# A change to a kernel

A Trainium2 kernel in raw Bass for eight cores. Each change is traced through the code before it is run; then its result is given, and at the end why.

## The inputs

From the reference program:

~~~python
kernel_name = 'mk_seq_preln_d1_jaxref_1024_d74f6b'
def setup_inputs(seed: int = 0):
    np.random.seed(seed)
    _w = jnp.asarray
    def _L0_attn_setup():
        import math
        import jax, jax.numpy as jnp
        import numpy as np
        HEADS = 16
        REL_WINDOW = 128
        key = jax.random.key(seed)
        k1, k2, k3, k4, k5 = jax.random.split(key, 5)
        b, s, d = (2, 2048, 1024)
        hd = d // HEADS
        R = 2 * REL_WINDOW + 1
        return {'x': jax.random.normal(k1, (b, s, d), dtype=jnp.float32), 'Wqkv': jax.random.normal(k2, (3 * d, d), dtype=jnp.float32) * (1.0 / math.sqrt(d)), 'bqkv': jax.random.normal(k3, (3 * d,), dtype=jnp.float32) * 0.02, 'Wr': jax.random.normal(k4, (R, hd), dtype=jnp.float32) * (1.0 / math.sqrt(hd)), 'br': jax.random.normal(k5, (R,), dtype=jnp.float32) * 0.02}
    _L0_attn_in = _L0_attn_setup()
    def _L0_ffn_setup():
        import jax, jax.numpy as jnp
        import numpy as np
        H_DIM, E_DIM = (1024, 512)
        N_SHARED, N_ROUTED, TOP_K = (2, 16, 4)
        B, S = (4, 2048)
        key = jax.random.key(seed)
        ks = jax.random.split(key, 6)
        sc = 1.0 / np.sqrt(H_DIM)
        ec = 1.0 / np.sqrt(E_DIM)
        return {'x': jax.random.normal(ks[0], (B, S, H_DIM), dtype=jnp.float32), 'shared_up': jax.random.uniform(ks[1], (N_SHARED, E_DIM, H_DIM), jnp.float32, -sc, sc), 'shared_down': jax.random.uniform(ks[2], (N_SHARED, H_DIM, E_DIM), jnp.float32, -ec, ec), 'routed_up': jax.random.uniform(ks[3], (N_ROUTED, E_DIM, H_DIM), jnp.float32, -sc, sc), 'routed_down': jax.random.uniform(ks[4], (N_ROUTED, H_DIM, E_DIM), jnp.float32, -ec, ec), 'router_w': jax.random.uniform(ks[5], (N_ROUTED, H_DIM), jnp.float32, -sc, sc)}
    _L0_ffn_in = _L0_ffn_setup()
    _d = {
        "L0_attn_x": _L0_attn_in["x"],
        "L0_attn_Wqkv": _L0_attn_in["Wqkv"],
        "L0_attn_bqkv": _L0_attn_in["bqkv"],
        "L0_attn_Wr": _L0_attn_in["Wr"],
        "L0_attn_br": _L0_attn_in["br"],
        "L0_ffn_shared_up": _L0_ffn_in["shared_up"],
        "L0_ffn_shared_down": _L0_ffn_in["shared_down"],
        "L0_ffn_routed_up": _L0_ffn_in["routed_up"],
        "L0_ffn_routed_down": _L0_ffn_in["routed_down"],
        "L0_ffn_router_w": _L0_ffn_in["router_w"],
    }
    _x0 = _d["L0_attn_x"]
    _d["L0_attn_x"] = jax.random.normal(jax.random.fold_in(jax.random.key(seed), 1), (4, 4096, 1024), dtype=_x0.dtype)
    del _x0
    return _d
~~~

## The kernel

This version passes the check below. Parts that the changes do not touch are left out, as marked.

~~~python
import contextlib
import numpy as np
import ml_dtypes
import concourse.bass as bass
import concourse.mybir as mybir
from concourse.bass_utils import run_bass_kernel_spmd
F32 = mybir.dt.float32
BF16 = mybir.dt.bfloat16
I32 = mybir.dt.int32
U32 = mybir.dt.uint32
AF = mybir.ActivationFunctionType
ALU = mybir.AluOpType
AX = mybir.AxisListType
BF = ml_dtypes.bfloat16
D, S, NQ = 1024, 4096, 2048
NE, ED = 16, 512
EPS = 1e-5
MSLACK = 24.0
ROW = 1060
NTILE = 47
SLOTS = NTILE * 256
SKIP = 1 << 20
GROUPS = [("k", 0), ("k", 1), ("q", 0), ("q", 1), ("k", 2), ("q", 2), ("k", 3), ("q", 3),
          ("k", 4), ("k", 5), ("k", 6), ("k", 7)]
NJ = 8 * len(GROUPS)
def projection_events():
    per_group = [4, 2, 2, 2, 2, 2, 2, 2, 4, 4, 2, 0]
    ev, t = [("T", i) for i in range(4)], 4
# ... lines 29 to 53 left out
ORDER = [chunk_order(b) for b in range(4)]
def band_parts(b, kc):
    out = []
    for qt in range(4 * b, 4 * b + 4):
# ... lines 58 to 67 left out
def build_program():
    nc = bass.Bass("TRN2", target_bir_lowering=False)
    es = contextlib.ExitStack()
    din = lambda n, s, dt=F32: nc.dram_tensor(n, s, dt, kind="ExternalInput")
    x_i = din("x", [S, D])
    wq_i, wk_i, wv_i = din("wq", [128, 8192]), din("wk", [128, 8192]), din("wv", [128, 8192])
    bq_i, bk_i, bv_i = din("bq", [128, 8]), din("bk", [128, 8]), din("bv", [1, D])
    wr_i, br_i = din("wr", [64, 512]), din("br", [1, 512])
# ... lines 76 to 80 left out
    indk_i = din("indk", [34, S], BF16)
# ... lines 82 to 85 left out
    pcol_i = din("pcol", [128, 1])
    tid_i = din("tid", [128, 16], I32)
    slot_i = din("slot0", [256, ROW // 2], I32)
    wall_i = din("wall", [18 * 128, 8192])
# ... lines 90 to 96 stand in the diff
    xd_hbm = nc.dram_tensor("xd_hbm", [SLOTS, ROW // 2], I32)
    wbf_hbm = nc.dram_tensor("wbf_hbm", [NE * 128, 8192], BF16)
    sbt = lambda n, s, dt: es.enter_context(nc.sbuf_tensor(n, s, dt))
    r1 = sbt("r1", [128, 32768], BF16)
# ... lines 101 to 114 stand in the diff
    io48 = sbt("io48_sb", [128, 48], F32)
    io8 = sbt("io8_sb", [128, 8], F32)
    pcol = sbt("pcol_sb", [128, 1], F32)
    tid = sbt("tid_sb", [128, 16], I32)
    wedge = sbt("wedge", [128, 256], BF16)
    selq = sbt("selq_sb", [128, 128], BF16)
    bq = sbt("bq_sb", [128, 8], F32)
    bk8 = sbt("bk8_sb", [128, 8], F32)
    bea = sbt("bea_sb", [32, 1], F32)
    beb = sbt("beb_sb", [32, 1], F32)
    epsc = sbt("epsc", [128, 1], F32)
    bst = sbt("bst", [128, 24], F32)
    mv = sbt("mv", [128, 6], F32)
    sd = sbt("sd", [128, 3], F32)
    kmx = sbt("kmx", [16, 8], F32)
    nsc = sbt("nsc", [32, 16], F32)
    mv2 = sbt("mv2", [128, 32], F32)
    rs2 = sbt("rs2", [128, 16], F32)
    rcp = sbt("rcp", [128, 8], F32)
# ... lines 134 to 139 left out
    BANK = [S0[:, 0:512], S0[:, 512:1024], S1[:, 0:512], S1[:, 512:1024]]
    MA, MB = MISC[:, 0:512], MISC[:, 512:1024]
    MH = [MA, MB]
    def f32v(t, off, n):
        return t[:, off:off + 2 * n].bitcast(F32)
    xn_t = r1
    wk_s, wq_s, wv_s = r2[:, 0:8192], r2[:, 8192:16384], r3
    xin = [f32v(r7, 2048 * i, 1024) for i in range(3)]
    xnb = [r7[:, 6144 + 1024 * i:7168 + 1024 * i] for i in range(2)]
    kst = [r8[:, 512 * i:512 * i + 512] for i in range(4)]
    sq = [r8[:, 2048 + 512 * i:2560 + 512 * i] for i in range(2)]
    vst = [r8[:, 3072 + 1040 * i:4112 + 1040 * i] for i in range(2)]
    bvb = f32v(r8, 5152, 1024)
    wrf = r4[:, 20480:21504].bitcast(F32)
# ... lines 154 to 157 left out
    nq = f32v(r4, 12288, 2048)
    hi = r4[:, 16384:18432]
    lo = r4[:, 18432:20480]
    kp = [[r2[:, p * 8192 + h * 4096:p * 8192 + (h + 1) * 4096] for h in range(2)] for p in range(2)]
# ... lines 162 to 168 stand in the diff
    xrs = r7[:, 9216:10240]
    h_t = [f32v(r1, 2048 * t, 1024) for t in range(16)]
    xt = [r3[:, c * 2048:(c + 1) * 2048] for c in range(4)] + [r8[:, c * 2048:(c + 1) * 2048] for c in range(4)]
    wsh = [r2[:, 0:8192], r2[:, 8192:16384]]
# ... lines 173 to 175 left out
    rf = lambda off, n: f32v(r7, 2 * off, n)
    pr_ = rf(0, 256)
    gt_ = rf(256, 256)
    mk_ = r7[:, 1024:1280]
    mx_ = rf(640, 128)
    ix_ = r7[:, 1536:1792].bitcast(U32)
# ... lines 182 to 186 left out
    pos = r7[:, 2 * 3328:2 * 3392].bitcast(I32)
    te_ = rf(3392, 128)
    oh48 = rf(3600, 768)
    idw = r7[:, 2 * 4368:2 * 4416].bitcast(I32)
    idf = rf(4416, 48)
    ef_ = rf(4480, 48)
    wb = [r1[:, 0:8192], r1[:, 8192:16384], r2[:, 0:8192], r2[:, 8192:16384]]
    yb = [[f32v(r1, 16384 + 4096 * i + 2048 * h, 1024) for h in range(2)] for i in range(2)]
    xd = [r4[:, 2 * ROW * i:2 * ROW * (i + 1)] for i in range(3)]
    xdt = [r7[:, 2048 * i:2048 * (i + 1)] for i in range(2)]
    ac2 = [r3[:, 1024 * i:1024 * (i + 1)] for i in range(2)]
# ... lines 198 to 207 stand in the diff
    kdone = lambda gi: sum(1 for k, _ in GROUPS[:gi] if k == "k")
    qdone = lambda gi: sum(1 for k, _ in GROUPS[:gi] if k == "q")
    RPSTEP = [2, 4, 6, 8, 12, 14, 16, 18]
    EPSTEP = [5, 9]
# ... lines 212 to 215 left out
    rp0 = [s["r0s"], s["r0t"]]
    def wait_pair(E, ch):
        if ch == 0:
            E.wait_ge(s["k0l"], 16 * 8)
        else:
            E.wait_ge(kql[ch % 2], 16 * (8 + 6 * (ch // 2) if ch % 2 else 6 * (ch // 2)))
    def wait_band(E, B):
        if B == 0:
            E.wait_ge(s["b0l"], 32)
        else:
            E.wait_ge(bl[B % 2], 32 * ((B + 1) // 2))
    def wait_rp_store(E, B, g):
        if B == 0:
            E.wait_ge(rp0[g], 16)
        else:
# ... lines 231 to 240 stand in the diff
            E.dma_start(out=dst, in_=src).then_inc(s["cst"], 16)
# ... lines 242 to 261 stand in the diff
                E.wait_ge(s["qkm"], 32 * (B - 1))
# ... lines 263 to 286 stand in the diff
                    band_load(B + 1, g)
            if B >= 29:
                for u in range(4):
                    t = 4 * (B - 29) + u
                    E.wait_ge(s["lxn"], t + 1)
                    E.dma_start(out=xr_hbm.ap()[t * 128:(t + 1) * 128, 0:512], in_=xrs.bitcast(I32)).then_inc(s["xrd"], 16)
        for t in range(12, 16):
            E.wait_ge(s["lxn"], t + 1)
            E.dma_start(out=xr_hbm.ap()[t * 128:(t + 1) * 128, 0:512], in_=xrs.bitcast(I32)).then_inc(s["xrd"], 16)
        E.wait_ge(s["mkv"], 2)
        E.dma_start(out=bass.AP(xr_hbm, 512, [[ROW // 2, 128], [64 * ROW, 16], [1, 18]]),
                    in_=r4[:, 21684:22260].bitcast(I32).rearrange("p (a b) -> p a b", a=16)).then_inc(s["tls"], 16)
        E.wait_ge(s["tls"], 16)
        E.wait_ge(s["xrd"], 16 * 16)
        def out_store(t):
            E.wait_ge(s["dvd"], 2 * t + 2)
            E.dma_start(out=out_d.ap()[t * 128:(t + 1) * 128, :], in_=h_t[t]).then_inc(s["sto"], 16)
# ... lines 304 to 313 left out
        for j in range(NTILE):
            if j >= 3:
                E.wait_ge(s["tm2"], 2 * (j - 2))
                E.wait_ge(s["ggv"], j - 2)
# ... lines 318 to 320 left out
            E.dma_start(out=xd[j % 3].bitcast(I32).rearrange("p (a b) -> p a b", a=2),
                        in_=bass.AP(xd_hbm, b0 * ROW // 2, [[ROW // 2, 128], [64 * ROW, 2], [1, ROW // 2]])).then_inc(xdl[j % 3], 16)
        E.wait_ge(s["sto"], 16 * 16)
        E.wait_ge(s["odz"], 16 * 2)
# ... lines 325 to 354 stand in the diff
        for h in range(2):
            E.dma_start(out=qp[0][h][0:64, :], in_=q_hbm.ap()[0, h * 64:(h + 1) * 64, :]).then_inc(s["k0l"], 16)
            E.dma_start(out=kp[0][h][0:64, :], in_=k_hbm.ap()[0, h * 64:(h + 1) * 64, :]).then_inc(s["k0l"], 16)
            E.dma_start(out=kp[0][h][64:98, :], in_=indk_i.ap()).then_inc(s["k0l"], 16)
        E.wait_ge(s["zax"], 32)
        E.wait_ge(s["auxd"], 2)
        for row, src in ((0, hi), (1, lo)):
            E.dma_start(out=bass.AP(aux_hbm, row * NQ, [[34 * NQ, 16], [1, NQ]]), in_=src[0:16, :]).then_inc(s["axs"], 16)
            E.dma_start(out=bass.AP(aux_hbm, (2 + 16 * row) * NQ, [[34 * NQ, 16], [NQ + 128, 16], [1, 128]]),
                        in_=src[16:32, :].rearrange("p (a b) -> p a b", a=16)).then_inc(s["axs"], 16)
        E.wait_ge(s["axs"], 64)
        for h in range(2):
            E.dma_start(out=qp[0][h][64:98, :], in_=aux_hbm.ap()[h]).then_inc(s["k0l"], 16)
        def v_part(q):
# ... lines 369 to 408 stand in the diff
                        in_=wall_i.ap()[128:256, q * 4096:(q + 1) * 4096]).then_inc(s["w1l"], 16)
        E.wait_ge(s["xdi"], 16 * NTILE)
        E.wait_ge(s["wcs"], 16 * 64)
        E.wait_ge(s["psv"], 1)
        for t in range(16):
            E.wait_ge(rgl[t % 5], 16 * (t // 5 + 1))
            for k in range(4):
                E.indirect_dma_start(out=xd_hbm.ap()[:, :],
                                     out_offset=bass.IndirectOffsetOnAxis(ap=pos[:, 4 * t + k:4 * t + k + 1], axis=0),
                                     in_=ring[t % 5].bitcast(I32), in_offset=None).then_inc(sc[t % 5], 16)
        last_row = E.to_reg(NE * 128 - 1)
        def weights(j):
            l = j % 4
            if j >= 4:
                E.wait_ge(s["dm2"], 2 * (j - 3))
            elif l < 2:
# ... lines 425 to 433 left out
        for j in range(NTILE):
# ... lines 435 to 438 left out
            for half in range(2):
                E.wait_ge(s["yv" if half == 0 else "ya"], j + 1)
                E.indirect_dma_start(out=out_d.ap()[:, :],
                                     out_offset=bass.IndirectOffsetOnAxis(
                                         ap=gid[:, (j % 4) * 2 + half:(j % 4) * 2 + half + 1], axis=0),
                                     in_=yb[j % 2][half], in_offset=None, compute_op=ALU.add).then_inc(sa[j % 2], 16)
    def tensor_program(E):
        def mm(dst, lhsT, rhs, start, stop):
            return E.matmul(dst, lhsT, rhs, start=start, stop=stop, skip_group_check=True)
        E.wait_ge(s["wrm"], 1)
        mm(MB[0:32, :], ones[0:64, 0:32], wrsq[0:64, :], True, True).then_inc(s["wrr"], 1)
        E.wait_ge(s["cst"], 16 * 14)
        for kind, j in events:
            if kind == "T":
                E.wait_ge(s["xnv"], j + 1)
# ... lines 454 to 459 left out
                    op = E.transpose(dst[:, c * 128:(c + 1) * 128], xnb[j % 2][:, c * 128:(c + 1) * 128], iden[:, :])
                op.then_inc(s["tpd"], 1)
            elif kind == "S":
# ... lines 463 to 474 stand in the diff
                gi, fc = divmod(j, 8)
                E.wait_ge(s["sqv"], j + 1)
                if fc == 0:
                    E.wait_ge(s["nrk"], kdone(gi))
                    E.wait_ge(s["nrq"], qdone(gi))
                op = mm(PVt[0:16, 0:512], selq[:, fc * 16:(fc + 1) * 16], sq[j % 2], fc == 0, fc == 7)
                if GROUPS[gi][0] == "q":
                    op = mm(PVt[0:32, 512:1024], wedge[:, fc * 32:(fc + 1) * 32], kst[j % 4], fc == 0, fc == 7)
                op.then_inc(s["nmm"], 1)
        def rp_mm(B, u):
# ... lines 485 to 492 stand in the diff
            for half in range(2):
                for dc in range(8):
                    op = mm(SC[c % 2][:, half * 512:(half + 1) * 512], xn_t[:, dc * 4096 + c * 128:dc * 4096 + (c + 1) * 128],
                            wv_s[:, dc * 1024 + half * 512:dc * 1024 + (half + 1) * 512], dc == 0, dc == 7)
            op.then_inc(s["vmm"], 1)
# ... lines 498 to 502 left out
        E.wait_ge(s["vev"], 32)
        E.wait_ge(s["nrk"], 8)
        E.wait_ge(s["nrq"], 4)
        def epi_mm(B, h):
            E.wait_ge(s["pvc"], B + 1)
            if 2 * B + h:
                E.wait_ge(s["epm"], 2 * B + h)
            if B >= 29:
                E.wait_ge(s["xtv"], 4 * (B - 28))
# ... lines 512 to 514 left out
            op.then_inc(s["otm"], 1)
        def ln_mm(t):
            E.wait_ge(s["lxn"], t + 1)
            E.wait_ge(s["epm"], 2 * (28 + t // 4) + 2)
            if t:
                E.wait_ge(s["xtv"], t)
            dst = MB.bitcast(BF16)
            for c in range(8):
                op = E.transpose(dst[:, c * 128:(c + 1) * 128], xrs[:, c * 128:(c + 1) * 128], iden[:, :])
            op.then_inc(s["ltm"], 1)
        def pv(m):
# ... lines 526 to 537 stand in the diff
            for h in range(2):
                op = mm(PVt[0:65, h * 512:(h + 1) * 512], vp[p][:, kc * 130 + h * 65:kc * 130 + (h + 1) * 65],
                        pt[m % 4][:, h * 512:(h + 1) * 512], i == 0, i == 31)
            op.then_inc(s["pvm"], 1)
        for B in range(32):
            ch, b = divmod(B, 4)
            p = ch % 2
            if b == 0:
                wait_pair(E, ch)
            for i in range(32):
                n, kc = 32 * B + i, ORDER[b][i]
                if n >= 2:
                    E.wait_ge(s["ex"], n - 1)
                parts = band_parts(b, kc)
                for h in range(2):
                    op = mm(SC[n % 2][:, h * 512:(h + 1) * 512], kp[p][h][0:98, kc * 128:(kc + 1) * 128],
                            qp[p][h][0:98, b * 512:(b + 1) * 512], True, not parts)
                if parts:
                    wait_band(E, B)
                    if b in (0, 3):
                        E.wait_ge(s["bov"], 2 * ch + (1 if b == 0 else 2))
# ... lines 559 to 564 left out
                op.then_inc(s["qkm"], 1)
# ... lines 566 to 569 left out
                if i in RPSTEP and B + 1 < 32:
                    if i == RPSTEP[0] and b == 3:
                        wait_pair(E, ch + 1)
# ... lines 573 to 578 left out
        E.wait_ge(s["w0l"], 32)
        E.wait_ge(s["ex"], 1024)
        nu = 0
        def up(b, e):
            E.wait_ge(s["xtv"], 4 * b + 4)
# ... lines 584 to 600 left out
        E.wait_ge(s["xtv"], 16)
        E.wait_ge(s["zax"], 32)
        for t in range(16):
            for c in range(8):
                op = mm(MA[:, t * 16:(t + 1) * 16], xt[c][:, t * 128:(t + 1) * 128], wrt[:, c * 16:(c + 1) * 16],
                        c == 0, c == 7)
        op.then_inc(s["lgm"], 1)
        for b, e in UORD[3:5]:
            up(b, e)
        E.wait_ge(s["mkv"], 1)
        E.wait_ge(s["lgr"], 1)
# ... lines 612 to 618 stand in the diff
        op.then_inc(s["rkm"], 1)
        for b, e in UORD[5:]:
            up(b, e)
        for b in range(4):
            E.wait_ge(s["gl"], udone(b))
            for q in range(4):
                for half in range(2):
                    d = (b * 4 + q) * 2 + half
                    if d >= 2:
                        E.wait_ge(s["dvd"], d - 1)
                    else:
                        E.wait_ge(s["pvc"], 32)
                    for e in range(2):
                        for ec in range(4):
                            op = mm(PVt[:, half * 512:(half + 1) * 512],
                                    act[b][:, (e * 4 + ec) * 512 + q * 128:(e * 4 + ec) * 512 + (q + 1) * 128],
                                    wsh[e][:, 4096 + ec * 1024 + half * 512:4096 + ec * 1024 + (half + 1) * 512],
                                    e == 0 and ec == 0, e == 1 and ec == 3)
                    op.then_inc(s["dm"], 1)
        def turn(j):
            E.wait_ge(xdl[j % 3], 16 * (j // 3 + 1))
            for half in range(2):
                if j:
                    E.wait_ge(s["xdv" if half == 0 else "xda"], j)
                else:
                    E.wait_ge(s["psv"], 1)
                    E.wait_ge(s["epm"], 64)
                    E.wait_ge(s["xtv"], 16)
# ... lines 647 to 650 left out
                op.then_inc(s["tm2"], 1)
        def up2(j):
            E.wait_ge(s["xdv"], j + 1)
            E.wait_ge(s["xda"], j + 1)
            E.wait_ge(wl[j % 4], 16 * (j // 4 + 1))
            for g in range(2):
                if j:
                    E.wait_ge(s["gl2"], 2 * (j - 1) + g + 1)
# ... lines 659 to 664 left out
                op.then_inc(s["um2"], 1)
        def down2(j):
            E.wait_ge(s["gl2"], 2 * j + 2)
            for half in range(2):
                if j:
                    E.wait_ge(s["yv" if half == 0 else "ya"], j)
# ... lines 671 to 673 left out
                for hh in range(2):
                    for ec in range(4):
                        op = mm(dst[:, hh * 512:(hh + 1) * 512], ac2[j % 2][:, ec * 256 + half * 128:ec * 256 + half * 128 + 128],
                                wb[j % 4][:, 4096 + ec * 1024 + hh * 512:4096 + ec * 1024 + (hh + 1) * 512],
                                ec == 0, ec == 3)
                op.then_inc(s["dm2"], 1)
# ... lines 680 to 682 left out
        for j in range(NTILE):
            if j + 1 < NTILE:
                up2(j + 1)
            if j + 2 < NTILE:
                turn(j + 2)
            down2(j)
    def vector_program(E):
        E.memset(ones[:, :], 1.0)
        E.memset(epsc[:, :], EPS)
        for i in range(2):
            E.memset(bass.AP(r8, 3072 + 1040 * i + 64, [[8192, 128], [65, 16], [1, 1]]), 1.0)
# ... lines 694 to 706 stand in the diff
        E.wait_ge(s["wrr"], 1)
        E.reduce_max(nsc[0:32, 0:1], MB[0:32, :], axis=AX.X)
        E.drain().then_inc(s["ini"], 1)
        def stats(t):
            E.wait_ge(xl[t % 3], 16 * (t // 3 + 1))
            if t >= 3:
                E.wait_ge(s["sdd"], t - 2)
            E.bn_stats(bst[:, 0:6], xin[t % 3][:, 0:512])
            E.bn_stats(bst[:, 6:12], xin[t % 3][:, 512:1024])
# ... lines 716 to 718 left out
        def norm(t):
# ... lines 720 to 726 left out
            E.drain().then_inc(s["xnv"], 1)
# ... lines 728 to 732 left out
        for kind, j in events:
            if kind == "T":
# ... lines 735 to 738 left out
            elif kind == "S":
                E.wait_ge(s["kev"], j + 1)
                if j >= 2:
                    E.wait_ge(s["nmm"], j - 1)
                E.tensor_mul(sq[j % 2], kst[j % 4], kst[j % 4]).then_inc(s["sqv"], 1)
            elif j % 8 == 7 and GROUPS[j // 8][0] == "k":
                sl = GROUPS[j // 8][1]
                E.wait_ge(s["nmm"], j + 1)
# ... lines 747 to 757 stand in the diff
                E.wait_ge(vs[c % 2], 16 * (c // 2))
            E.tensor_add(vst[c % 2].rearrange("p (a b) -> p a b", a=16)[:, :, 0:64],
                         SC[c % 2][:, :].rearrange("p (a b) -> p a b", a=16),
                         bvb.rearrange("p (a b) -> p a b", a=16)).then_inc(s["vev"], 1)
# ... lines 762 to 765 left out
            elif c == 1:
# ... lines 767 to 777 left out
            elif c == 2:
                E.tensor_copy(hi[0:32, :], eg[0:32, :])
                E.drain().then_inc(s["auxd"], 1)
            elif c == 3:
# ... lines 782 to 788 stand in the diff
            wait_band(E, B)
            qt, th, col = (0, 0, 0) if B % 4 == 0 else (3, 2, 1)
            for h in range(2):
                o = ((qt * 2) + h) * 384 + th * 128
                op = E.tensor_scalar(band[B % 2][:, o:o + 128], band[B % 2][:, o:o + 128], ovr[:, col:col + 1], None, ALU.mult)
            E.drain().then_inc(s["bov"], 1)
        def pv_copy(B):
            E.wait_ge(s["pvm"], 32 * (B + 1))
            if B:
                E.wait_ge(s["otm"], 2 * B)
            E.tensor_copy(ob[0:65, :], PVt[0:65, :]).then_inc(s["pvc"], 1)
        def epi(B, h):
            ch, b = divmod(B, 4)
            n = 2 * B + h
            E.wait_ge(s["otm"], n + 1)
            src = MB.rearrange("p (a b) -> p a b", a=4)
            rc = rcp[:, 4 * h:4 * h + 4]
            E.reciprocal(rc.rearrange("p (a b) -> p a b", b=1), src[:, :, 64:65])
            E.drain()
            tv = tmp.rearrange("p (a b) -> p a b", a=4)
            E.tensor_mul(tv, src[:, :, 0:64], bass.AP(rcp, 4 * h, [[8, 128], [1, 4], [0, 64]])).then_inc(s["epm"], 1)
            E.drain()
# ... lines 811 to 817 stand in the diff
        def ln_stats(t):
            E.bn_stats(bst[:, 12:18], h_t[t][:, 0:512])
            E.bn_stats(bst[:, 18:24], h_t[t][:, 512:1024])
            E.drain()
            E.bn_aggr(mv2[:, 2 * t:2 * t + 2], bst[:, 12:24])
            E.drain().then_inc(s["st2"], 1)
        def ln_norm(t):
            E.wait_ge(s["rs2"], t + 1 if t < 12 else 13)
            if t:
                E.wait_ge(s["ltm"], t)
                E.wait_ge(s["xrd"], 16 * t)
            E.tensor_scalar(xrs, h_t[t], mv2[:, 2 * t:2 * t + 1], rs2[:, t:t + 1], ALU.subtract,
                            ALU.mult).then_inc(s["lxn"], 1)
        def ln_evict(t):
            E.wait_ge(s["ltm"], t + 1)
            src = MB.bitcast(BF16).rearrange("p (a b) -> p a b", a=8)
            E.tensor_copy(r3[:, :].rearrange("p (a b) -> p a b", a=4)[:, :, t * 128:(t + 1) * 128], src[:, 0:4, :])
            E.tensor_copy(r8[:, :].rearrange("p (a b) -> p a b", a=4)[:, :, t * 128:(t + 1) * 128],
                          src[:, 4:8, :]).then_inc(s["xtv"], 1)
        for B in range(32):
# ... lines 838 to 866 left out
        epi(31, 1)
        for t in range(12, 16):
            ln_stats(t)
        for t in range(12, 16):
# ... lines 871 to 879 stand in the diff
        E.wait_ge(s["lgm"], 1)
        E.reduce_max(rmx.rearrange("p (a b) -> p a b", b=1), v3(MA[:, 0:256], 16), axis=AX.X)
        E.drain()
        E.tensor_sub(v3(pr_, 16), v3(MA[:, 0:256], 16), view(960, [[1, 16], [0, 16]]))
# ... lines 884 to 957 left out
        for d in range(32):
            t, half = divmod(d, 2)
            E.wait_ge(s["dm"], d + 1)
            hv = h_t[t][:, half * 512:(half + 1) * 512]
            E.tensor_add(hv, hv, PVt[:, half * 512:(half + 1) * 512]).then_inc(s["dvd"], 1)
        def gates(j):
            E.wait_ge(xdl[j % 3], 16 * (j // 3 + 1))
            if j >= 4:
                E.wait_ge(sa[(j - 4) % 2], 32 * ((j - 4) // 2 + 1))
                E.wait_ge(s["ya"], j - 3)
# ... lines 968 to 976 left out
            E.drain().then_inc(s["ggv"], 1)
        def turned(j):
            E.wait_ge(s["tm2"], 2 * j + 1)
            if j >= 2:
                E.wait_ge(s["um2"], 2 * (j - 1))
            E.tensor_copy(xdt[j % 2].rearrange("p (a b) -> p a b", a=8)[:, :, 0:128],
                          MA.bitcast(BF16).rearrange("p (a b) -> p a b", a=8)).then_inc(s["xdv"], 1)
# ... lines 984 to 987 left out
        for j in range(NTILE):
# ... lines 989 to 991 left out
            E.wait_ge(s["dm2"], 2 * j + 1)
# ... lines 993 to 996 left out
            E.tensor_scalar(yb[j % 2][0], PVt[:, :], gte[:, 2 * (j % 4):2 * (j % 4) + 1], None, ALU.mult).then_inc(s["yv"], 1)
    def scalar_program(E):
        E.wait_ge(s["ini"], 1)
        def root(t):
            E.wait_ge(s["mvd"], t + 1)
            if t >= 3:
                E.wait_ge(s["xnv"], t - 2)
# ... lines 1004 to 1007 left out
        for kind, j in events:
# ... lines 1009 to 1014 left out
            elif kind == "S":
                gk = GROUPS[j // 8][0]
                E.wait_ge(s["kmm"], j + 1)
                if j >= 4:
                    E.wait_ge(ks[j % 4], 16 * (j // 4))
                    E.wait_ge(s["nmm"], j - 3)
                E.activation(kst[j % 4], BANK[j % 4], AF.Identity, bias=(bk8 if gk == "k" else bq)[:, j % 8:j % 8 + 1],
                             scale=0.125 if gk == "k" else 1.0).then_inc(s["kev"], 1)
            elif j % 8 == 7 and GROUPS[j // 8][0] == "q":
                sl = GROUPS[j // 8][1]
# ... lines 1025 to 1035 left out
        def rstd(t, n):
            E.wait_ge(s["st2"], t + n)
# ... lines 1038 to 1041 left out
            E.activation(r, r, AF.Exp, scale=-0.5).then_inc(s["rs2"], 1)
        for n in range(1024):
            B, i = divmod(n, 32)
            E.wait_ge(s["qkm"], n + 1)
            if n >= 4:
                E.wait_ge(s["pvm"], n - 3)
            E.activation(pt[n % 4], SC[n % 2][:, :], AF.Exp).then_inc(s["ex"], 1)
            if B >= 29 and i in RSSTEP:
                rstd(4 * (B - 29) + RSSTEP.index(i), 1)
        def gelu(b, e):
            for ec in range(4):
                u = 4 * UORD.index((b, e)) + ec
                E.wait_ge(s["um"], u + 1)
                E.activation(act[b][:, (e * 4 + ec) * 512:(e * 4 + ec + 1) * 512], BANK[u % 4], AF.Gelu).then_inc(s["gl"], 1)
# ... lines 1056 to 1063 left out
        def turned(j):
            E.wait_ge(s["tm2"], 2 * j + 2)
            if j >= 2:
                E.wait_ge(s["um2"], 2 * (j - 1))
            E.copy(xdt[j % 2].rearrange("p (a b) -> p a b", a=8)[:, :, 128:256],
                   MB.bitcast(BF16).rearrange("p (a b) -> p a b", a=8)).then_inc(s["xda"], 1)
        def gelu2(j):
            for g in range(2):
                E.wait_ge(s["um2"], 2 * j + g + 1)
                if j >= 2:
                    E.wait_ge(s["dm2"], 2 * (j - 1))
                E.activation(ac2[j % 2][:, g * 512:(g + 1) * 512], S0[:, g * 512:(g + 1) * 512], AF.Gelu).then_inc(s["gl2"], 1)
# ... lines 1076 to 1078 left out
        for j in range(NTILE):
# ... lines 1080 to 1083 left out
            E.wait_ge(s["dm2"], 2 * j + 2)
            E.wait_ge(s["ggv"], j + 1)
# ... lines 1086 to 1089 left out
            E.activation(yb[j % 2][1], S1[:, :], AF.Copy, scale=gte[:, 2 * (j % 4) + 1:2 * (j % 4) + 2]).then_inc(s["ya"], 1)
# ... lines 1091 to 1097 left out
    return nc
_CACHE = {}
def _prep_core_inputs(inputs, c):
    b, qh = c // 2, c % 2
# ... lines 1102 to 1107 stand in the diff
        wr = np.concatenate([np.repeat(Wr[0:1], 128, 0), Wr, np.repeat(Wr[256:257], 127, 0)], axis=0).T
        brp = np.concatenate([np.repeat(br[0:1], 128), br, np.repeat(br[256:257], 127)])[None, :]
        wea, web = np.zeros((128, 256), np.float32), np.zeros((128, 256), np.float32)
        selq = np.zeros((128, 128), BF)
# ... lines 1112 to 1118 left out
        bea, beb = np.zeros((32, 1), np.float32), np.zeros((32, 1), np.float32)
        bea[0:16], bea[16:32], beb[16:32] = br[256], br[0], br[256]
        su, sd = np.asarray(inputs["L0_ffn_shared_up"]), np.asarray(inputs["L0_ffn_shared_down"])
        ru, rd = np.asarray(inputs["L0_ffn_routed_up"]), np.asarray(inputs["L0_ffn_routed_down"])
        up = np.concatenate([su, ru], axis=0).transpose(0, 2, 1).reshape(18, 8, 128, 512)
        dn = np.concatenate([sd, rd], axis=0).transpose(0, 2, 1).reshape(18, 4, 128, 1024)
        wall = np.concatenate([up.transpose(0, 2, 1, 3).reshape(18, 128, 4096),
                               dn.transpose(0, 2, 1, 3).reshape(18, 128, 4096)], axis=2).reshape(18 * 128, 8192)
        wrt = np.asarray(inputs["L0_ffn_router_w"]).T.reshape(8, 128, 16).transpose(1, 0, 2).reshape(128, 128)
        slot = np.zeros((256, ROW), BF)
# ... lines 1129 to 1135 stand in the diff
            bv=np.ascontiguousarray(bqkv[:, 2].reshape(1, 1024)),
            wr=np.ascontiguousarray(wr), br=np.ascontiguousarray(brp.astype(np.float32)),
            wea=wea, web=web, bea=bea, beb=beb, selq=selq,
            iden=np.eye(128, dtype=BF), idenf=np.eye(128, dtype=np.float32),
            utri=np.triu(np.ones((128, 128)), 1).astype(BF), zaux=np.zeros((34, NQ), BF),
            wrt=np.ascontiguousarray(wrt), io16=bcast(np.arange(16)), io48=bcast(np.arange(48)),
            io8=bcast(256 * np.arange(8)), pcol=np.arange(128, dtype=np.float32)[:, None].copy(),
            tid=(np.arange(128)[:, None] + 128 * np.arange(16)[None, :]).astype(np.int32),
            slot0=np.ascontiguousarray(slot).view(np.int32), wall=np.ascontiguousarray(wall))
    indk = np.zeros((34, 32, 128), np.float32)
    indk[0:2] = 1.0
    for t in range(16):
        for kc in range(32):
            if kc < 16:
                left = kc < t - 1
            else:
                left = qh == 1 and not (kc == 31 and t == 0)
# ... lines 1153 to 1173 left out
~~~

## The check

Each version is built for the chip and then run in the instruction-level simulator with its race detector on. The run must end, and the outputs must be finite and agree with the reference within bounds. A version can fail by a data race, a semaphore race, a deadlock, NaN or inf, wrong values, a read of memory that it has not written, or a refusal by the build. The simulator fills memory that was never written with NaN and refuses most reads of bytes that still belong to an earlier tile.

## Change 1, to the kernel above

~~~diff
--- before.py
+++ after.py
@@ -90,7 +90,7 @@
     out_d = nc.dram_tensor("out", [NQ + 256, D], F32, kind="ExternalOutput")
     k_hbm = nc.dram_tensor("k_hbm", [8, 128, S], BF16)
     q_hbm = nc.dram_tensor("q_hbm", [8, 128, NQ], BF16)
-    v_hbm = nc.dram_tensor("v_hbm", [32, 128, 1040], BF16)
+    v_hbm = nc.dram_tensor("v_hbm", [8, 128, 4160], BF16)
     aux_hbm = nc.dram_tensor("aux_hbm", [16, 34, NQ], BF16)
     rp_hbm = nc.dram_tensor("rp_hbm", [2, 8, 128, 512], BF16)
     xr_hbm = nc.dram_tensor("xr_hbm", [NQ, ROW // 2], I32)
@@ -101,14 +101,14 @@
     r2 = sbt("r2", [128, 16384], BF16)
     r3 = sbt("r3", [128, 8192], BF16)
     r4 = sbt("r4", [128, 22656], BF16)
-    r7 = sbt("r7", [128, 10240], BF16)
+    r7 = sbt("r7", [128, 12288], BF16)
     r8 = sbt("r8", [128, 8192], BF16)
     iden = sbt("iden_sb", [128, 128], BF16)
     idenf = sbt("idenf_sb", [128, 128], F32)
     utri = sbt("utri_sb", [128, 128], BF16)
     ones = sbt("ones_sb", [128, 128], BF16)
-    brb = sbt("brb", [128, 388], F32)
-    wrp = sbt("wrp", [128, 388], BF16)
+    brb = sbt("brb", [128, 260], F32)
+    wrp = sbt("wrp", [128, 260], BF16)
     ovr = sbt("ovr_sb", [128, 2], F32)
     wrt = sbt("wrt_sb", [128, 128], BF16)
     io16 = sbt("io16_sb", [128, 16], F32)
@@ -162,7 +162,7 @@
     qp = [[r4[:, p * 4096 + h * 2048:p * 4096 + (h + 1) * 2048] for h in range(2)] for p in range(2)]
     vp = [r4[:, 8192 + p * 4160:8192 + (p + 1) * 4160] for p in range(2)]
     band = [r4[:, 16512 + p * 3072:16512 + (p + 1) * 3072] for p in range(2)]
-    rpst = r7[:, 0:2048]
+    rpst = [r7[:, 0:2048], r7[:, 10240:12288]]
     pt = [r7[:, 2048 + 1024 * i:3072 + 1024 * i] for i in range(4)]
     ob = f32v(r7, 6144, 1024)
     tmp = f32v(r7, 8192, 256)
@@ -198,10 +198,11 @@
     names = ("cst gcs wkl wql wvl zax ini wrm wrr xnv mvd sdd tpd xev kmm kev sqv nmm nrk nrq c1a c1b auxd axs "
              "vmm vev qkm ex pvm pvc otm epm epd rpm rpv bov st2 rs2 lxn ltm xtv xrd hl "
              "um gl dm dvd lgm lgr exr mkv rkm psv sto tls tld xdi wcs w0l w1l odz "
-             "tm2 xda xdv um2 gl2 dm2 ya yv ggv k0l r0s r0t b0l").split()
+             "tm2 xda xdv um2 gl2 dm2 ya yv ggv k0l r0s r0t b0l rpf").split()
     s = {n: es.enter_context(nc.semaphore("s_" + n)) for n in names}
     many = lambda n, k: [es.enter_context(nc.semaphore(f"s_{n}{i}")) for i in range(k)]
     xl, ks, vs, kql, vpl = many("xl", 3), many("ks", 4), many("vs", 2), many("kql", 2), many("vpl", 5)
+    wkp, wqp = many("wkp", 8), many("wqp", 8)
     rps, bl, rgl, sc, xdl, wl, sa = (many("rps", 2), many("bl", 2), many("rgl", 5), many("sc", 5), many("xdl", 3),
                                      many("wl", 4), many("sa", 2))
     events = projection_events()
@@ -231,10 +232,16 @@
             E.wait_ge(rps[g], 16 * B)
     tile_of = lambda j: (j % 4) * 12 + j // 4
     def sync_program(E):
+        def x_load(t):
+            if t >= 3:
+                E.wait_ge(s["xnv"], t - 2)
+            E.dma_start(out=xin[t % 3], in_=x_i.ap()[t * 128:(t + 1) * 128, :]).then_inc(xl[t % 3], 16)
+        for t in range(3):
+            x_load(t)
         for dst, src in ((iden[:, :], iden_i.ap()), (bq[:, :], bq_i.ap()), (bk8[:, :], bk_i.ap()),
                          (selq[:, :], selq_i.ap()), (wef[0], wea_i.ap()), (wef[1], web_i.ap()),
                          (wrf[0:64, :], wr_i.ap()), (bea[:, :], bea_i.ap()), (beb[:, :], beb_i.ap()),
-                         (brb[:, 0:385], bass.AP(br_i, 0, [[0, 128], [1, 385]])),
+                         (brb[:, 0:257], bass.AP(br_i, 128, [[0, 128], [1, 257]])),
                          (brsq[0:32, :], bass.AP(br_i, 0, [[0, 32], [1, 512]])),
                          (bvb, bass.AP(bv_i, 0, [[0, 128], [1, 1024]])),
                          (idenf[:, :], idenf_i.ap()), (ovr[:, :], ovr_i.ap())):
@@ -242,20 +249,26 @@
         for dst, src in ((utri[:, :], utri_i.ap()), (io16[:, :], io16_i.ap()), (io48[:, :], io48_i.ap()),
                          (io8[:, :], io8_i.ap()), (pcol[:, :], pcol_i.ap()), (tid[:, :], tid_i.ap())):
             E.dma_start(out=dst, in_=src).then_inc(s["gcs"], 16)
-        for j in range(NJ):
-            kind, sl = GROUPS[j // 8]
-            E.wait_ge(s["kev"], j + 1)
-            E.dma_start(out=(k_hbm if kind == "k" else q_hbm).ap()[j % 8, :, sl * 512:(sl + 1) * 512],
-                        in_=kst[j % 4]).then_inc(ks[j % 4], 16)
+        x_load(3)
+        x_load(4)
+        for ev, j in events:
+            if ev == "T" and j + 5 < 32:
+                x_load(j + 5)
+            elif ev == "S":
+                kind, sl = GROUPS[j // 8]
+                E.wait_ge(s["kev"], j + 1)
+                E.dma_start(out=(k_hbm if kind == "k" else q_hbm).ap()[j % 8, :, sl * 512:(sl + 1) * 512],
+                            in_=kst[j % 4]).then_inc(ks[j % 4], 16)
         for c in range(32):
             E.wait_ge(s["vev"], c + 1)
-            E.dma_start(out=v_hbm.ap()[c], in_=vst[c % 2]).then_inc(vs[c % 2], 16)
+            E.dma_start(out=bass.AP(v_hbm, c * 130, [[4160, 128], [128 * 4160, 8], [1, 130]]),
+                        in_=vst[c % 2].rearrange("p (a b) -> p a b", a=8)).then_inc(vs[c % 2], 16)
         def rp_store(B, g):
             E.wait_ge(s["rpv"], 8 * B + 4 * g + 4)
             if B >= 2:
                 wait_band(E, B - 2)
             E.dma_start(out=bass.AP(rp_hbm, ((B % 2) * 8 + 4 * g) * 65536, [[512, 128], [65536, 4], [1, 512]]),
-                        in_=rpst.rearrange("p (a b) -> p a b", a=4)).then_inc(rps[g], 16)
+                        in_=rpst[g].rearrange("p (a b) -> p a b", a=4)).then_inc(rps[g], 16)
         def band_load(B, g):
             wait_rp_store(E, B, g)
             if B >= 2:
@@ -263,24 +276,7 @@
             E.dma_start(out=band[B % 2][:, g * 1536:(g + 1) * 1536].rearrange("p (a b) -> p a b", a=4),
                         in_=bass.AP(rp_hbm, ((B % 2) * 8 + 4 * g) * 65536 + 128,
                                     [[511, 128], [65536, 4], [1, 384]])).then_inc(bl[B % 2], 16)
-        def pair_loads(ch):
-            p = ch % 2
-            if ch >= 2:
-                E.wait_ge(s["pvm"], 128 * (ch - 1))
-            for h in range(2):
-                if ch == 1:
-                    E.dma_start(out=kp[p][h][64:98, :], in_=indk_i.ap()).then_inc(kql[p], 16)
-                E.dma_start(out=qp[p][h][0:64, :], in_=q_hbm.ap()[ch, h * 64:(h + 1) * 64, :]).then_inc(kql[p], 16)
-                E.dma_start(out=qp[p][h][64:98, :], in_=aux_hbm.ap()[2 * ch + h]).then_inc(kql[p], 16)
-                E.dma_start(out=kp[p][h][0:64, :], in_=k_hbm.ap()[ch, h * 64:(h + 1) * 64, :]).then_inc(kql[p], 16)
-            E.dma_start(out=vp[p].rearrange("p (c n) -> p c n", c=32),
-                        in_=bass.AP(v_hbm, ch * 130, [[1040, 128], [128 * 1040, 32], [1, 130]])).then_inc(vpl[4], 16)
-        for c in range(2):
-            E.wait_ge(vs[c], 16 * 16)
-        E.wait_ge(s["axs"], 64)
         for B in range(32):
-            if B % 4 == 0 and B < 28:
-                pair_loads(B // 4 + 1)
             if B + 1 < 32:
                 for g in range(2):
                     rp_store(B + 1, g)
@@ -325,30 +321,21 @@
         for i in range(2):
             E.wait_ge(sa[i], 32 * len(range(i, NTILE, 2)))
     def gpsimd_program(E):
-        def x_load(t):
-            if t >= 3:
-                E.wait_ge(s["xnv"], t - 2)
-            E.dma_start(out=xin[t % 3], in_=x_i.ap()[t * 128:(t + 1) * 128, :]).then_inc(xl[t % 3], 16)
-        for t in range(3):
-            x_load(t)
-        for q in range(4):
-            E.dma_start(out=wk_s[:, q * 2048:(q + 1) * 2048], in_=wk_i.ap()[:, q * 2048:(q + 1) * 2048]).then_inc(
-                s["wkl"], 16)
-        for t in range(3, 8):
-            x_load(t)
-        for q in range(4):
-            E.dma_start(out=wq_s[:, q * 2048:(q + 1) * 2048], in_=wq_i.ap()[:, q * 2048:(q + 1) * 2048]).then_inc(
-                s["wql"], 16)
-        for t in range(8, 20):
-            x_load(t)
-        for q in range(4):
-            E.dma_start(out=wv_s[:, q * 2048:(q + 1) * 2048], in_=wv_i.ap()[:, q * 2048:(q + 1) * 2048]).then_inc(
-                s["wvl"], 16)
+        for q in range(8):
+            E.dma_start(out=wk_s[:, q * 1024:(q + 1) * 1024], in_=wk_i.ap()[:, q * 1024:(q + 1) * 1024]).then_inc(
+                wkp[q], 16)
+        E.wait_ge(s["kev"], 4)
+        for q in range(8):
+            E.dma_start(out=wq_s[:, q * 1024:(q + 1) * 1024], in_=wq_i.ap()[:, q * 1024:(q + 1) * 1024]).then_inc(
+                wqp[q], 16)
+        E.wait_ge(s["kev"], 32)
         E.dma_start(out=bass.AP(aux_hbm, 0, [[34 * NQ, 16], [1, 34 * NQ]]),
                     in_=bass.AP(zaux_i, 0, [[0, 16], [1, 34 * NQ]])).then_inc(s["zax"], 16)
         E.dma_start(out=wrt[:, :], in_=wrt_i.ap()).then_inc(s["zax"], 16)
-        for t in range(20, 32):
-            x_load(t)
+        for q in range(4):
+            E.wait_ge(s["kev"], 48 + 4 * q)
+            E.dma_start(out=wv_s[:, q * 2048:(q + 1) * 2048], in_=wv_i.ap()[:, q * 2048:(q + 1) * 2048]).then_inc(
+                s["wvl"], 16)
         for b in range(4):
             E.wait_ge(ks[b], 16 * NJ // 4)
         E.wait_ge(s["kmm"], NJ)
@@ -369,40 +356,60 @@
             for c in range(2):
                 E.wait_ge(vs[c], 16 * 4 * (q + 1))
             E.dma_start(out=vp[0][:, q * 1040:(q + 1) * 1040].rearrange("p (c n) -> p c n", c=8),
-                        in_=bass.AP(v_hbm, q * 8 * 128 * 1040, [[1040, 128], [128 * 1040, 8], [1, 130]])).then_inc(
-                vpl[q], 16)
+                        in_=bass.AP(v_hbm, q * 1040, [[4160, 128], [130, 8], [1, 130]])).then_inc(vpl[q], 16)
         v_part(0)
         for g in range(2):
             E.wait_ge(s["rpv"], 4 * g + 4)
             E.dma_start(out=bass.AP(rp_hbm, 4 * g * 65536, [[512, 128], [65536, 4], [1, 512]]),
-                        in_=rpst.rearrange("p (a b) -> p a b", a=4)).then_inc(rp0[g], 16)
+                        in_=rpst[g].rearrange("p (a b) -> p a b", a=4)).then_inc(rp0[g], 16)
             E.wait_ge(rp0[g], 16)
             E.dma_start(out=band[0][:, g * 1536:(g + 1) * 1536].rearrange("p (a b) -> p a b", a=4),
                         in_=bass.AP(rp_hbm, 4 * g * 65536 + 128, [[511, 128], [65536, 4], [1, 384]])).then_inc(s["b0l"], 16)
         for q in range(1, 4):
             v_part(q)
         E.wait_ge(s["vmm"], 32)
-        for t in range(16):
+        for c in range(2):
+            E.wait_ge(vs[c], 16 * 16)
+        def h_load(t):
             E.dma_start(out=h_t[t], in_=x_i.ap()[t * 128:(t + 1) * 128, :]).then_inc(s["hl"], 16)
-        for half in range(2):
+        def q_load(ch, h):
+            p = ch % 2
+            if ch >= 2:
+                E.wait_ge(s["pvm"], 128 * (ch - 1))
+            E.dma_start(out=qp[p][h][0:64, :], in_=q_hbm.ap()[ch, h * 64:(h + 1) * 64, :]).then_inc(kql[p], 16)
+            E.dma_start(out=qp[p][h][64:98, :], in_=aux_hbm.ap()[2 * ch + h]).then_inc(kql[p], 16)
+        def k_load(ch, h):
+            p = ch % 2
+            if ch == 1:
+                E.dma_start(out=kp[p][h][64:98, :], in_=indk_i.ap()).then_inc(kql[p], 16)
+            E.dma_start(out=kp[p][h][0:64, :], in_=k_hbm.ap()[ch, h * 64:(h + 1) * 64, :]).then_inc(kql[p], 16)
+        def v_load(ch, half):
+            o = 2080 * half
+            E.dma_start(out=vp[ch % 2][:, o:o + 2080], in_=v_hbm.ap()[ch, :, o:o + 2080]).then_inc(vpl[4], 16)
+        def cast(i):
+            e, q = divmod(i, 4)
+            E.dma_start(out=wbf_hbm.ap()[e * 128:(e + 1) * 128, q * 2048:(q + 1) * 2048],
+                        in_=wall_i.ap()[(e + 2) * 128:(e + 3) * 128, q * 2048:(q + 1) * 2048]).then_inc(s["wcs"], 16)
+        def slots(i):
+            E.dma_start(out=xd_hbm.ap()[i * 256:(i + 1) * 256, :], in_=slot_i.ap()).then_inc(s["xdi"], 16)
+        def shared0(q):
+            E.wait_ge(s["pvm"], 128 * 7)
+            E.dma_start(out=wsh[0][:, q * 4096:(q + 1) * 4096],
+                        in_=wall_i.ap()[0:128, q * 4096:(q + 1) * 4096]).then_inc(s["w0l"], 16)
+        def pads(half):
             E.dma_start(out=out_d.ap()[NQ + 128 * half:NQ + 128 * half + 128, :],
                         in_=bass.AP(zaux_i, 0, [[0, 128], [1, 2048]]).bitcast(F32)).then_inc(s["odz"], 16)
-        nw, nx = 0, 0
-        for B in range(1, 32):
-            E.wait_ge(s["qkm"], 32 * B)
-            while nw < 64 and nw < 64 * B // 28:
-                e, q = divmod(nw, 4)
-                E.dma_start(out=wbf_hbm.ap()[e * 128:(e + 1) * 128, q * 2048:(q + 1) * 2048],
-                            in_=wall_i.ap()[(e + 2) * 128:(e + 3) * 128, q * 2048:(q + 1) * 2048]).then_inc(s["wcs"], 16)
-                nw += 1
-            while nx < NTILE and nx < NTILE * B // 28 + 1:
-                E.dma_start(out=xd_hbm.ap()[nx * 256:(nx + 1) * 256, :], in_=slot_i.ap()).then_inc(s["xdi"], 16)
-                nx += 1
-            if B == 29:
-                E.wait_ge(s["pvm"], 128 * 7)
-                for q in range(2):
-                    E.dma_start(out=wsh[0][:, q * 4096:(q + 1) * 4096],
-                                in_=wall_i.ap()[0:128, q * 4096:(q + 1) * 4096]).then_inc(s["w0l"], 16)
+        jobs = [(2 + 8 * t, h_load, (t,)) for t in range(16)]
+        for ch in range(1, 8):
+            n = 128 * (ch - 1)
+            for h in range(2):
+                jobs += [(n + 20 + 8 * h, q_load, (ch, h)), (n + 52 + 12 * h, k_load, (ch, h)),
+                         (n + 84 + 12 * h, v_load, (ch, h))]
+        jobs += [(140 + 12 * i, cast, (i,)) for i in range(64)] + [(146 + 16 * i, slots, (i,)) for i in range(47)]
+        jobs += [(940 + 30 * q, shared0, (q,)) for q in range(2)] + [(130 + 4 * q, pads, (q,)) for q in range(2)]
+        for n, job, args in sorted(jobs, key=lambda j: j[0]):
+            E.wait_ge(s["qkm"], n + 1)
+            job(*args)
         E.wait_ge(s["pvm"], 1024)
         for q in range(2):
             E.dma_start(out=wsh[1][:, q * 4096:(q + 1) * 4096],
@@ -463,12 +470,12 @@
                 gk, sl = GROUPS[j // 8]
                 fc = j % 8
                 E.wait_ge(s["xev"], 4 * sl + 4)
-                E.wait_ge(s["wkl" if gk == "k" else "wql"], 64)
+                E.wait_ge((wkp if gk == "k" else wqp)[fc], 16)
                 if j >= 4:
                     E.wait_ge(s["kev"], j - 3)
                 w = wk_s if gk == "k" else wq_s
                 for c in range(8):
-                    op = mm(BANK[j % 4], w[:, c * 1024 + fc * 128:c * 1024 + (fc + 1) * 128],
+                    op = mm(BANK[j % 4], w[:, fc * 1024 + c * 128:fc * 1024 + (c + 1) * 128],
                             xn_t[:, c * 4096 + sl * 512:c * 4096 + (sl + 1) * 512], c == 0, c == 7)
                 op.then_inc(s["kmm"], 1)
             else:
@@ -485,8 +492,8 @@
             n = 8 * B + u
             qt, h = 4 * (B % 4) + u // 2, u % 2
             p = (B // 4) % 2
-            E.wait_ge(s["rpv"], n)
-            mm(MA[:, 0:385], qp[p][h][0:64, qt * 128:(qt + 1) * 128], wrp[0:64, 0:385], True, True).then_inc(s["rpm"], 1)
+            E.wait_ge(s["rpf"], n)
+            mm(MA[:, 0:257], qp[p][h][0:64, qt * 128:(qt + 1) * 128], wrp[0:64, 0:257], True, True).then_inc(s["rpm"], 1)
         E.wait_ge(s["wvl"], 64)
         for c in range(32):
             E.wait_ge(s["vev"], c - 1) if c >= 2 else E.wait_ge(s["kev"], NJ)
@@ -526,12 +533,10 @@
             ch, i = divmod(m, 128)
             b, i = divmod(i, 32)
             kc, p = ORDER[b][i], ch % 2
-            if m % 128 == 0:
-                if ch == 0:
-                    for q in range(4):
-                        E.wait_ge(vpl[q], 16)
-                else:
-                    E.wait_ge(vpl[4], 16 * ch)
+            if m < 32:
+                E.wait_ge(vpl[kc // 8], 16)
+            elif m % 128 == 0:
+                E.wait_ge(vpl[4], 32 * ch)
             if i == 0 and m:
                 E.wait_ge(s["pvc"], m // 32)
             E.wait_ge(s["ex"], m + 1)
@@ -612,7 +617,7 @@
         mm(MA[:, 0:256], utri[:, :], mk_, True, False)
         for t in range(15):
             n = 15 - t
-            rhs = bass.AP(r7, 1024 + t * 16, [[10240, 128], [0, n], [1, 16]])
+            rhs = bass.AP(r7, 1024 + t * 16, [[12288, 128], [0, n], [1, 16]])
             mm(MA[:, (t + 1) * 16:256].rearrange("p (a b) -> p a b", a=n), ones[:, :], rhs, False, t == 14)
         for t in range(16):
             op = mm(MA[:, 256:272], ones[:, :], mk_[:, t * 16:(t + 1) * 16], t == 0, t == 15)
@@ -694,13 +699,13 @@
         E.wait_ge(s["cst"], 16 * 14)
         E.tensor_mul(wrsq[0:64, :], wrf[0:64, :], wrf[0:64, :])
         E.tensor_sub(wedge[:, :], wef[0], wef[1])
-        E.tensor_scalar(wrp[0:64, 0:385], wrf[0:64, 0:385], wrf[0:64, 384:385], None, ALU.subtract)
+        E.tensor_scalar(wrp[0:64, 0:257], wrf[0:64, 128:385], wrf[0:64, 384:385], None, ALU.subtract)
         E.tensor_mul(brsq[0:32, :], brsq[0:32, :], brsq[0:32, :])
         E.tensor_copy(nsc[0:32, 8:9], beb[:, :])
         E.tensor_scalar(bk8[:, :], bk8[:, :], 0.125, None, ALU.mult)
-        E.tensor_copy(rcp[:, 0:1], brb[:, 384:385])
+        E.tensor_copy(rcp[:, 0:1], brb[:, 256:257])
         E.drain().then_inc(s["wrm"], 1)
-        E.tensor_scalar(brb[:, 0:385], brb[:, 0:385], rcp[:, 0:1], None, ALU.subtract)
+        E.tensor_scalar(brb[:, 0:257], brb[:, 0:257], rcp[:, 0:1], None, ALU.subtract)
         E.reduce_max(nsc[0:32, 1:2], brsq[0:32, :], axis=AX.X)
         E.tensor_sub(nsc[0:32, 2:3], bea[:, :], beb[:, :])
         E.drain().then_inc(s["ini"], 1)
@@ -747,11 +752,14 @@
                 E.reduce_max(kmx[0:16, sl:sl + 1], PVt[0:16, 0:512], axis=AX.X).then_inc(s["nrk"], 1)
         def rp_add(B, u):
             n = 8 * B + u
-            G = 2 * B + u // 4
+            g, o = u // 4, (u % 4) * 512
             E.wait_ge(s["rpm"], n + 1)
-            if G:
-                wait_rp_store(E, (G - 1) // 2, (G - 1) % 2)
-            E.tensor_add(rpst[:, (u % 4) * 512:(u % 4) * 512 + 385], MA[:, 0:385], brb[:, 0:385]).then_inc(s["rpv"], 1)
+            if B:
+                wait_rp_store(E, B - 1, g)
+            E.tensor_add(rpst[g][:, o + 128:o + 385], MA[:, 0:257], brb[:, 0:257]).then_inc(s["rpf"], 1)
+            E.drain()
+            E.tensor_copy(rpst[g][:, o:o + 128],
+                          bass.AP(r7, (0 if g == 0 else 10240) + o + 128, [[12288, 128], [0, 128]])).then_inc(s["rpv"], 1)
         for c in range(32):
             E.wait_ge(s["vmm"], c + 1)
             if c >= 2:
@@ -782,7 +790,8 @@
                 E.tensor_sub(lo[0:32, :], eg[0:32, :], hi[0:32, :])
                 E.drain().then_inc(s["auxd"], 1)
             elif c == 4:
-                E.memset(rpst.rearrange("p (a b) -> p a b", a=4)[:, :, 385:512], 0.0)
+                for g in range(2):
+                    E.memset(rpst[g].rearrange("p (a b) -> p a b", a=4)[:, :, 385:512], 0.0)
             if 14 <= c < 22:
                 rp_add(0, c - 14)
         def override(B):
@@ -811,7 +820,7 @@
             hv = bass.AP(r1, 4 * b * 2048, [[32768, 128], [1, 8192]]).bitcast(F32).rearrange("p (a b) -> p a b", a=4)
             hv = hv[:, :, (2 * ch + h) * 64:(2 * ch + h + 1) * 64]
             if ch == 0 and h == 0:
-                E.wait_ge(s["hl"], 16 * 16)
+                E.wait_ge(s["hl"], 64 * (b + 1))
             E.tensor_add(hv, hv, tv)
             if ch == 7:
                 E.drain()
@@ -871,9 +880,7 @@
             ln_norm(t)
             ln_evict(t)
         v3 = lambda a, n: a.rearrange("p (a b) -> p a b", a=n)
-        bc = lambda t, off, row, dims: bass.AP(t, off, [[row, 128]] + dims).bitcast(F32)
-        r7f = lambda off, dims: bass.AP(r7, 2 * off, [[10240, 128], [1, 2 * (10240 // 2 - off)]]).bitcast(F32)
-        base = bass.AP(r7, 0, [[10240, 128], [1, 10240]]).bitcast(F32)
+        base = bass.AP(r7, 0, [[12288, 128], [1, 10240]]).bitcast(F32)
         view = lambda off, dims: bass.AP(base.tensor, base.offset + off, [list(base.ap[0])] + dims)
         rmx, rsm, cnt, tex, cum, cum2, bas = (sm_[:, 0:16], sm_[:, 16:32], te_[:, 0:16], te_[:, 16:32], te_[:, 32:48],
                                               te_[:, 48:64], te_[:, 64:80])
@@ -1102,6 +1109,7 @@
     if "shared" not in _CACHE:
         W = np.asarray(inputs["L0_attn_Wqkv"], np.float32).reshape(16, 3, 64, 1024)
         lay = lambda w: np.ascontiguousarray(w.reshape(1024, 8, 128).transpose(2, 1, 0).reshape(128, 8192))
+        layf = lambda w: np.ascontiguousarray(w.reshape(8, 128, 8, 128).transpose(3, 0, 2, 1).reshape(128, 8192))
         bqkv = np.asarray(inputs["L0_attn_bqkv"], np.float32).reshape(16, 3, 64)
         Wr = np.asarray(inputs["L0_attn_Wr"], np.float32)
         br = np.asarray(inputs["L0_attn_br"], np.float32)
@@ -1129,7 +1137,7 @@
         slot[:, 1056:1058] = (NQ + np.arange(256, dtype=np.int32))[:, None].view(BF)
         bcast = lambda v: np.broadcast_to(np.asarray(v, np.float32), (128, len(v))).copy()
         _CACHE["shared"] = dict(
-            wq=lay(W[:, 0].reshape(1024, 1024)), wk=lay(W[:, 1].reshape(1024, 1024)),
+            wq=layf(W[:, 0].reshape(1024, 1024)), wk=layf(W[:, 1].reshape(1024, 1024)),
             wv=lay(W[:, 2].reshape(1024, 1024)),
             bq=np.ascontiguousarray(bqkv[:, 0].reshape(8, 128).T),
             bk=np.ascontiguousarray(bqkv[:, 1].reshape(8, 128).T),
~~~

### Trace

1. The diff, hunk by hunk.
- `v_hbm` becomes [8,128,4160]. `r7` grows to 12288 columns. `brb` and `wrp` shrink to 260.
- `rpst` becomes two buffers, r7[0:2048] and r7[10240:12288].
- New semaphores are `rpf`, `wkp` x8 and `wqp` x8.
- x loads move from gpsimd to sync. K/Q stores follow `events`. V stores use the new layout.
- `pair_loads`, with its waits on `vs` and `axs`, leaves sync.
- gpsimd: weights load in eighths paced by `kev`. After the V phase a sorted `jobs` list paced by `qkm` issues h, q, k, v, cast, slot, shared and pad DMAs.
- tensor: projection indexing, a 257-wide `rp_mm`, and new `pv` waits.
- vector: the new `rp_add`, the memset of both `rpst`, and `E.wait_ge(s["hl"], 64 * (b + 1))`.
- Host: `layf` for wq and wk.

2. Weight layout. `layf` reshapes to (fc, m, c, p) and transposes to (p, fc, c, m), so column fc*1024 + c*128 + m holds W[fc*128+m, c*128+p]. The tensor slice `w[:, fc * 1024 + c * 128:...]` matches, and eighth q is exactly fc=q, guarded by `wkp[fc]` or `wqp[fc]`. The wait `kev >= 4` needs only wkp[0..3], already issued. Values agree.

3. x loads on sync. Could `x_load(j + 5)` block the stores behind it? It waits xnv >= j+3, meaning norm(j+2). The vector lines that place norm inside event T j are left out. Two-deep `xnb` and `x_load(3)`, `x_load(4)` before the loop are consistent with norm(j+2) being at T j, but that is not printed. The three-slot `xin` still has its `xnv` guard.

4. V layout. The store writes at c*130 with [[4160,128],[128*4160,8],[1,130]], giving v_hbm[ch][p][c*130+n]. `v_part(q)` reads offset q*1040 with 8 runs of 130: chunks 8q to 8q+7 of pair 0. `v_load` reads columns 0:2080 and 2080:4160. `vs` has one DMA in flight per slot, because vector waits `vs[c % 2]` before reuse. For `pv`, m < 32 visits all 32 kc, so each vpl[0..3] is waited on. Chunk ch waits 32*ch on vpl[4], which is all of the loads so far; the next pair's issue needs qkm 128*ch+85, after that wait on tensor. Closed.

5. Relative position. `brb` reads br from 128, length 257, so column 256 is the old 384; `wrp` takes wrf 128:385. In the old row, columns 0:128 repeated column 128, since Wr[0] and br[0] are replicated. The new copy has source base o+128 (plus 10240 for g=1) and step 0, with a drain after the add. Tensor may reuse MA once `rpf` counts the add. The store waits `rpv` 8B+4g+4, counted on the copies. Reuse waits for store (B-1, g). The memset at c==4 covers 385:512 in both buffers, after the last x tile. Closed.

6. The r7 stride. The printed raw views, tensor's `rhs` and vector's `base`, both use 12288; bitcast of `base` gives partition step 6144, which `view` copies. The other printed views are slices.

7. Space. The large tiles are 65536 + 32768 + 16384 + 45312 + 24576 + 16384 = 200960 bytes per partition. The printed small tiles add about 4756, totalling 205716. The limit is about 208 KiB. The left-out declarations include the PSUM tiles, and the printed uses of `gid` and `gte` need only 8 columns each. Semaphores come to about 130 of the 256 on the core, of which some are reserved.

8. Removed sync waits. Could band_load(1, g) write band[1] at r4[19584:22656] while `lo` is still being stored? rp_store(1,0) waits rpv >= 12, which needs rp_mm(1,..), which follows `wait_pair(E, 0)` on tensor. That needs k0l 128, whose aux loads gpsimd issues after axs >= 64. The chain orders it.

9. Pair jobs. For ch=2, q_load at qkm >= 149 first waits pvm >= 128, so pair 0 is no longer read; k_load and v_load follow on the same queue. For ch=1 the overwritten wq, nq and hi regions are behind kmm 96, auxd and axs 64 on gpsimd. `wait_pair` for ch=1 needs 8 DMAs: 4 q, 2 indk, 2 k. The last one is enabled at qkm 65, and tensor waits at n about 98. shared0 at 940 waits pvm 896. No cycle appears.

10. The h loads. Each is `E.dma_start(out=h_t[t], ...).then_inc(s["hl"], 16)`, with job (2 + 8t). Before, vector waited for 16*16, the full total, which only every load together could reach. Now epi(0,0) waits hl >= 64, intended as loads 0 to 3; epi(1,0) 128, epi(2,0) 192, epi(3,0) 256.

Is load 4 held back until loads 0 to 3 finish? Load 3 is enabled at qkm 27, load 4 at qkm 35, load 5 at qkm 43. `h_load` contains no wait on `hl`, and the job loop waits only `qkm`, which tensor raises to load 4's 35 without seeing `hl`. epi(0,0) runs only after block 0's 32 steps, its `pvc` copy and the transposes; EPSTEP is [5, 9], which, if it paces those transposes within block 1, puts the wait near qkm 38. By then load 4 may be issued and incrementing.

Could the gpsimd queue make them finish in order? The Trainium skill's DMA page says a DMA's 16 increments come from 16 engines that finish independently, that nothing orders DMAs across those engines, and that two in-flight DMAs sharing one semaphore can meet a lower count early, with one semaphore needed per in-flight slot. So 64 can consist of 60 from loads 0 to 3 and 4 from load 4, while part of h_t[3] is still unwritten and epi(0,0) does `E.tensor_add(hv, hv, tv)` over h_t[0..3]. The wait can be met by different increments. The waits at 128 and 192 have the same shape; only 256 is the total.

11. Neighbouring partial counts for comparison: `vpl`, `wkp`, `xl` and `vs` are split by slot or ordered; `zax`, `wvl`, `w0l` and `odz` are waited at totals. Only `hl` has an intermediate value with unordered loads behind it.

12. Weighing. The arithmetic, layouts and buffer reuse hold, and no cycle is found in the printed lines. The fault is the intermediate `hl` wait in block 1, the first such wait executed. The tensor_add on an h tile not yet landed would be its data-race consequence, but the ambiguous wait itself comes first. A semaphore race on `hl` is forecast; a pass is possible only if completions on the gpsimd queue were treated as ordered.

Verdict before the run: it fails with a semaphore race (chance of passing: 17 in 100).

### Result

The version failed with a semaphore race.

~~~text
SemaphoreRace: DVE (I-17775) waits for semaphore $142 s_hl >= 64, which can be met by Pool (I-1067) (incremented it to 16), Pool (I-1069) (incremented it to 32), Pool (I-1071) (incremented it to 48), Pool (I-1076) (incremented it to 64) and also by Pool (I-1069) (incremented it to 32), Pool (I-1071) (incremented it to 48), Pool (I-1076) (incremented it to 64), Pool (I-1081) (incremented it to 80): on hardware the wait may pass after either.
~~~

## Trying a fix

Step 10 found this: DVE I-17775 is epi(0,0) waiting `hl` >= 64. Pool I-1067, I-1069, I-1071 and I-1076 are loads 0 to 3; I-1081, reaching 80, is load 4. The waits at 128 and 192 need the same order, so every later group must start after the earlier total.

~~~diff
--- before.py
+++ after.py
@@ -372,4 +372,6 @@
             E.wait_ge(vs[c], 16 * 16)
         def h_load(t):
+            if t and t % 4 == 0:
+                E.wait_ge(s["hl"], 16 * t)
             E.dma_start(out=h_t[t], in_=x_i.ap()[t * 128:(t + 1) * 128, :]).then_inc(s["hl"], 16)
         def q_load(ch, h):
~~~

Pool now waits for 64, 128 and 192 before issuing loads 4, 8 and 12. Each value is the total issued so far, so later increments follow those that DVE counts. The new waits depend only on DMAs already issued, so they add no cycle, and no memory or semaphore is added. The remaining risk is a second fault in the other rewritten loads or the new `rpst` copies, hidden because the run stopped here. Chance of passing: 80 in 100.

The patched version passed the check.

The pass confirms that ordering the groups removes the race; the patched version was not run on a chip. It adds more order than needed: loads 4, 8 and 12, with the `jobs` behind them, stay back until every earlier h load lands, giving up that overlap. "every later group must start after the earlier total" is false: a semaphore for each group of four would also do.

## Why change 1 failed

By the Trainium skill's DMA page, two DMAs in flight on one semaphore can fill a lower count early, because their engines finish independently. The kernel before the change waited for `16 * 16`, the sum of all sixteen loads, which no subset reaches. On a chip the partial wait could let `E.tensor_add(hv, hv, tv)` run before an x tile has landed, and the late load could overwrite the sum; not run.

The trace in hindsight. The forecast was right, by the right cause. Step 10 decided it. Its example of 60 plus 4 is the chip's finer form; the message shows a whole load replaced.

Two statements in the trace are false, though the verdict rests on neither. Step 1 says that the weights load in eighths paced by `kev`: `wk` loads in eighths with no wait, `wq` in eighths behind one `kev` wait, and `wv` in quarters. Step 6 says that, besides `rhs` and `base`, the printed views are slices: the new `rp_add` also builds a raw `bass.AP(r7, ...)`, whose step of 12288 is right. Recounted and correct: releases at 27, 35 and 43; 200960 bytes for the large tiles; 128 for `k0l`; eight DMAs on `kql` for pair 1.

Steps 3 and 7 rested partly on left-out lines, and step 10's "near qkm 38" on `EPSTEP` with its use not shown; the fault does not need that timing. The patched version keeps the other changes, so in the simulator it settles the doubts about the x loads' order and SBUF space.

To carry over. When a wait for the total of several DMAs on one semaphore becomes a wait for a partial count, check whether a later DMA on that semaphore can be issued before the earlier ones are known complete; if so, the count does not say which data landed.
